# A change to a kernel

A Trainium2 kernel in raw Bass for eight cores. Each change is traced through the code before it is run; then its result is given, and at the end why.

## The inputs

The reference program's inputs, by name, type and shape, before any split over the cores:

~~~text
L0_attn_a_x: float32 [8, 2048, 1024]
L0_attn_a_Wq: float32 [1024, 1024]
L0_attn_a_Wk: float32 [1024, 1024]
L0_attn_a_Wv: float32 [1024, 1024]
L0_attn_b_norm1_w: float32 [1024]
L0_attn_b_Wq: float32 [1024, 1024]
L0_attn_b_Wk: float32 [1024, 1024]
L0_attn_b_Wv: float32 [1024, 1024]
L0_attn_b_beta_w: float32 [1024, 1]
L0_attn_b_beta_b: float32 [1]
L0_attn_b_Wo: float32 [1024, 1024]
L0_attn_b_alpha_logit: float32 [1024]
L0_attn_b_norm2_w: float32 [1024]
L0_attn_b_w_gate: float32 [1024, 2048]
L0_attn_b_w_up: float32 [1024, 2048]
L0_attn_b_w_down: float32 [2048, 1024]
L0_ffn_w_router: float32 [1024]
L0_ffn_W1: float32 [1024, 4096]
L0_ffn_b1: float32 [4096]
L0_ffn_W2: float32 [4096, 1024]
L0_ffn_b2: float32 [1024]
~~~

## The kernel

This version passes the check below. Parts that the changes do not touch are left out, as marked.

~~~python
import numpy as np
import ml_dtypes
from contextlib import ExitStack
import concourse.bass as bass
import concourse.mybir as mybir
from concourse.bass_utils import run_bass_kernel_spmd
F32 = mybir.dt.float32
BF16 = mybir.dt.bfloat16
I32 = mybir.dt.int32
AF = mybir.ActivationFunctionType
ALU = mybir.AluOpType
AX = mybir.AxisListType.X
BF = ml_dtypes.bfloat16
P = 128
B = 8
T = 2048
# ... lines 17 to 21 left out
NT = T // P
# ... lines 23 to 31 left out
def build_consts():
    c = {}
    c['ident16'] = np.eye(P, dtype=np.float32).astype(BF)
# ... lines 35 to 37 left out
    ii = np.arange(P)[None, :]
# ... lines 39 to 41 left out
    c['ones16'] = np.ones((P, 1), dtype=np.float32).astype(BF)
# ... lines 43 to 57 left out
SIGNALS = [
# ... lines 59 to 169 left out
    [('v0_gat5', 16), ('v1_gat5', 16)],
    [('v0_gat6', 16), ('v1_gat6', 16)],
    [('v0_gat7', 16), ('v1_gat7', 16)],
    [('v0_selt', 8), ('v1_selt', 8)],
    [('v0_selev', 8), ('v1_selev', 8)],
    [('v0_meta', 1), ('v1_meta', 1)],
    [('v0_h1mm', 72), ('v1_h1mm', 72)],
    [('v0_gelu', 72), ('v1_gelu', 72)],
    [('v0_h2mm', 64), ('v1_h2mm', 64)],
    [('v0_h2ev', 64), ('v1_h2ev', 64)],
    [('v0_scl', 8), ('v1_scl', 8)],
    [('v1_sadd', 128)],
    [('v0_xln', 16), ('v1_xln', 16)],
    [('v1_xst', 64)],
    [('v0_upd0', 64)],
    [('v0_upd1', 64)],
    [('ab_xst0', 16)],
    [('ab_xst1', 16)],
    [('ab_xst2', 16)],
    [('ab_xst3', 16)],
    [('zrow', 16)],
    [('v0_ldw1', 64), ('v1_ldw1', 64)],
    [('v0_ldw2', 64), ('v1_ldw2', 64)],
    [('v0_ldw2b', 16)],
    [('v0_ldr', 16), ('v1_ldr', 16)],
    [('v0_ldb2', 16), ('v1_ldb2', 16)],
# ... lines 196 to 201 stand in the diff
        self.nc = nc
        self.es = es
    def sb(self, name, shape, dtype):
        return self.es.enter_context(self.nc.sbuf_tensor(name, list(shape), dtype))
    def ps(self, name, shape, dtype=F32):
        return self.es.enter_context(self.nc.psum_tensor(name, list(shape), dtype))
def build_nc():
    consts = build_consts()
    nc = bass.Bass('TRN2', target_bir_lowering=False)
    x_all = nc.dram_tensor('x_all', [B, T, D], F32, kind='ExternalInput').ap()
    wD = {}
    for nm, shape in [('aWq', [D, D]), ('aWk', [D, D]), ('aWv', [D, D]), ('f_router', [1, D]), ('fW1', [D, FF]), ('fb1', [P, FF // P]), ('fW2', [FF, D]), ('fb2', [1, D]), ('b_n1', [P, D // P]), ('bWq', [D, D]), ('bWk', [D, D]), ('bWv', [D, D]), ('b_betaw', [P, D // P]), ('b_betab', [1, 1]), ('bWo', [D, D]), ('b_alpha', [P, D // P]), ('b_n2', [P, D // P]), ('b_gate', [D, HID]), ('b_up', [D, HID]), ('b_down', [HID, D])]:
        wD[nm] = nc.dram_tensor(nm, shape, F32, kind='ExternalInput').ap()
    cD = {}
    for nm, arr in consts.items():
        dt = BF16 if arr.dtype == BF else F32
        cD[nm] = nc.dram_tensor('c_' + nm, list(arr.shape), dt, kind='ExternalInput').ap()
    out = nc.dram_tensor('out', [T, D], F32, kind='ExternalOutput').ap()
    sel_dram = nc.dram_tensor('sel_dram', [T, SELW // 2], F32)
    y_dram = nc.dram_tensor('y_dram', [T, D], F32)
    upd_dram = nc.dram_tensor('upd_dram', [T // 2 + 1, D], F32)
    cD['zrow'] = nc.dram_tensor('c_zrow', [1, D], F32, kind='ExternalInput').ap()
    es = ExitStack()
    with es:
        b = Mem(nc, es)
        emit(b, consts, cD, wD, x_all, out, sel_dram, upd_dram, y_dram)
    return nc
def emit(b, consts, cD, wD, x_all, out, sel_dram, upd_dram, y_dram):
# ... lines 230 to 238 left out
    def sem(name):
        return handles[name]
    def at(name, count):
        return bases[name] + count
# ... lines 243 to 248 left out
    cS = {}
    for nm, arr in consts.items():
        dt = BF16 if arr.dtype == BF else F32
        cS[nm] = b.sb('cs_' + nm, arr.shape, dt)
# ... lines 253 to 276 left out
    m_rec, m_score, m_dot, m_a1, m_a2, m_red, m_nb, m_cum = (coef[:, k * NT:(k + 1) * NT] for k in range(8))
    arena = (nc.sbuf_base + 31) // 32 * 32
    def at_kib(name, shape, dtype, kib):
        return nc.alloc_sbuf_tensor_at(name, list(shape), dtype, offset=arena + int(kib * 1024))
    xfm16 = at_kib('xln_fm', (P, ND * T), BF16, 66)
    wg_buf = at_kib('wg_buf', (P, ND * D), BF16, 34)
    xb16 = at_kib('gate_prod', (P, 8192), BF16, 50)
    h_fm = at_kib('h_fm', (P, ND * T), BF16, 34)
    wu_buf = at_kib('wu_buf', (P, ND * D), BF16, 98)
    wd_buf = at_kib('wd_buf', (P, ND * D), BF16, 0)
    dot_scr = at_kib('dot_scr', (P, 2 * D), BF16, 116)
    m_rot = [at_kib('m_rot0', (P, D), BF16, 32), at_kib('m_rot1', (P, D), BF16, 134.25)]
    dot_scrs = [[dot_scr[:, 0:D], dot_scr[:, D:2 * D]], [m_rot[0][:, :], m_rot[1][:, :]]]
    r_bcs = [at_kib('r_bc', (P, D), F32, 120), at_kib('r_bc1', (P, D), F32, 130.25)]
    b2_bcs = [at_kib('b2_bc', (P, D), F32, 124), at_kib('b2_bc1', (P, D), F32, 52)]
    bwk = at_kib('bwk', (P, ND * D), BF16, 100)
    bwv = at_kib('bwv', (P, ND * D), BF16, 116)
    MOD_AT = [dict(xn=0, acc=0, sel_fm=34, w1=50, sel_tok=100, h1q=66, w2=84, sdg=100, cmp=108),
              dict(xn=122, acc=65, sel_fm=0, w1=16, sel_tok=97.5, h1q=34, w2=114, sdg=98, cmp=106)]
    MOD_SHAPE = dict(xn=((P, NT * SELW), BF16), acc=((P, 8 * D), F32), sel_fm=((P, ND * D), BF16), w1=((P, ND * D), BF16),
                     sel_tok=((P, 8 * SELW), BF16), h1q=((P, 8 * D), BF16), w2=((P, ND * D), BF16), sdg=((P, T), F32), cmp=((P, 2 * T), BF16))
    for at_ in MOD_AT:
        at_.update(onehot=at_['sdg'], rowv=at_['sdg'] + 4, prm=at_['sdg'] + 5)
    MOD_SHAPE.update(onehot=((P, NT * P), BF16), rowv=((P, 16 * NT), BF16), prm=((P, 18 * NT), F32))
    mod_buf = [{nm: at_kib(f'm{inv}_{nm}', (P, 4 * SELW) if (inv, nm) == (1, 'xn') else MOD_SHAPE[nm][0], MOD_SHAPE[nm][1], kib)
                for nm, kib in MOD_AT[inv].items()} for inv in range(2)]
# ... lines 303 to 308 stand in the diff
        pa = [es_ps.enter_context(nc.psum_tensor(f'{name}_a{i}', [P, 512], F32)) for i in range(6)]
        pr = es_ps.enter_context(nc.psum_tensor(f'{name}_r', [P, 1024], F32))
        es_ps.close()
        return pa, pr
    def fill_rows(g, inv):
        rows = mod_buf[inv]['xn'].bitcast(F32)[:, :].rearrange('p (tt e) -> p tt e', tt=mod_rows[inv])
        g.memset(rows[:, :, D // 2 + 1:SELW // 2], 0.0).then_inc(sem(f'v{inv}_xpad'), 1)
    def center_router(v, r_bc):
        v.tensor_reduce(out=m_red[:, 0:1], in_=r_bc[:, :], axis=AX, op=ALU.add)
        v.drain()
        v.tensor_scalar(out=m_red[:, 0:1], in0=m_red[:, 0:1], scalar1=-1.0 / D, scalar2=None, op0=ALU.mult)
        v.drain()
        v.tensor_scalar(out=r_bc[:, :], in0=r_bc[:, :], scalar1=m_red[:, 0:1], scalar2=None, op0=ALU.add)
        v.drain()
    def router_dot_tile(v, inv, tt, i):
        ii = v.scalar_tensor_tensor(out=dot_scrs[inv][i % 2], in0=x_tok[:, tt * D:(tt + 1) * D], scalar=1.0, in1=r_bcs[inv][:, :],
                                    op0=ALU.mult, op1=ALU.mult, accum_out=m_dot[:, tt:tt + 1])
        if i % 2 == 1:
            v.drain()
        return ii
    def emit_attn_a():
        wv32 = at_kib('wv32', (P, ND * D), F32, 0)
        y_fm = at_kib('y_fm', (P, ND * T), BF16, 0)
        wq16 = at_kib('wq16', (P, ND * D), BF16, 32)
        wk16 = at_kib('wk16', (P, ND * D), BF16, 64)
        x_last = at_kib('x_last', (P, 2 * D), F32, 48)
# ... lines 335 to 451 left out
        def attn_a_scalar(s):
            def stats(gi):
                js = [j for j in range(4) if 4 * (gi % 2) + j not in DVE_STATS]
                s.drain()
                for q, j in enumerate(js):
# ... lines 457 to 459 left out
                    s.activation(out=scr_s[:, q * D:(q + 1) * D], in_=x_tile(n), func=AF.Identity, scale=1.0 / (32.0 * D),
                                 accum_out=mv[:, 2 * n:2 * n + 1])
                s.drain()
                for q, j in enumerate(js):
                    n = 4 * gi + j
                    ii = s.activation(out=scr_s[:, q * D:(q + 1) * D], in_=x_tile(n), func=AF.Square, scale=-1.0 / 32.0,
                                      bias=mv[:, 2 * n:2 * n + 1], accum_out=mv[:, 2 * n + 1:2 * n + 2])
                ii.then_inc(sem('a_stat'), 1)
            def own_norm(tt):
# ... lines 469 to 471 left out
                s.activation(out=onmr[:, tt:tt + 1], in_=nmean[:, tt:tt + 1], func=AF.Identity, scale=orst[:, tt:tt + 1])
# ... lines 473 to 475 left out
                s.activation(out=ownln[:, :], in_=x_tile(B * tt), func=AF.Identity, scale=orst[:, tt:tt + 1],
                             bias=onmr[:, tt:tt + 1]).then_inc(sem('a_ownln'), 1)
            def z_scale(tt):
# ... lines 479 to 482 left out
                s.activation(out=z_of(tt), in_=x_tile(n), func=AF.Identity, scale=coef[:, n:n + 1]).then_inc(sem('a_z'), 1)
            def q_evict(tt):
# ... lines 485 to 487 left out
                for h in range(2):
                    ii = s.activation(out=x_tok[:, tt * D + h * 512:tt * D + (h + 1) * 512],
                                      in_=qps[:, h * 512:(h + 1) * 512], func=AF.Identity)
                ii.then_inc(sem('a_qev'), 1)
            for k, dt in enumerate((2, 3, 6, 7)):
# ... lines 493 to 496 left out
                ii = s.activation(out=scr_s[:, k % 3 * D:(k % 3 + 1) * D], in_=wv32[:, dt * D:(dt + 1) * D], func=AF.Identity,
                                  accum_out=wvs_col[:, dt:dt + 1])
# ... lines 499 to 510 left out
            for i in range(NT):
# ... lines 512 to 519 left out
                s.activation(out=scr_s[:, 0:D], in_=x_tok[:, tt * D:(tt + 1) * D], func=AF.Identity, scale=1.0 / (32.0 * D),
                             accum_out=ag2[:, 2 * tt:2 * tt + 1])
                s.drain()
                s.activation(out=scr_s[:, D:2 * D], in_=x_tok[:, tt * D:(tt + 1) * D], func=AF.Square, scale=-1.0 / 32.0,
                             bias=ag2[:, 2 * tt:2 * tt + 1], accum_out=ag2[:, 2 * tt + 1:2 * tt + 2]).then_inc(sem('a_tstat'), 1)
        @blk.tensor
        def attn_a_tensor(t):
# ... lines 527 to 546 left out
            def own_transpose(tt):
# ... lines 548 to 550 left out
                for dt in range(ND):
                    ii = t.transpose(out=trq[:, dt * P:(dt + 1) * P], in_=ownln[:, dt * P:(dt + 1) * P],
                                     identity=cS['ident16'][:, :])
# ... lines 554 to 567 left out
            def y_transpose(tt):
# ... lines 569 to 571 left out
                for dt in range(ND):
                    ii = t.transpose(out=try_[:, dt * P:(dt + 1) * P], in_=y16[:, dt * P:(dt + 1) * P],
                                     identity=cS['ident16'][:, :])
# ... lines 575 to 604 left out
        def attn_a_vector(v):
            for dt in (0, 1, 4, 5):
                if dt % 2 == 0:
                    v.wait_ge(sem(f'a_wv{dt // 2}'), at(f'a_wv{dt // 2}', 16))
                ii = v.tensor_reduce(out=wvs_col[:, dt:dt + 1], in_=wv32[:, dt * D:(dt + 1) * D], axis=AX, op=ALU.add)
            ii.then_inc(sem('a_wvsum_v'), 1)
            def tiles(gi):
                for j in range(4):
# ... lines 613 to 618 left out
                    v.scalar_tensor_tensor(out=scr_v[:, j % 2 * D:(j % 2 + 1) * D], in0=x_tile(n), scalar=1.0, in1=wvs_bc[:, :],
                                           op0=ALU.mult, op1=ALU.mult, accum_out=dotw[:, n:n + 1])
# ... lines 621 to 627 left out
            def coefs(gi):
                c0 = 4 * gi
                v.wait_ge(sem('a_stat'), at('a_stat', gi + 1))
                v.tensor_scalar(out=inv4[:, 0:4], in0=mv[:, 2 * c0 + 1:2 * c0 + 8:2], scalar1=1e-05, scalar2=None, op0=ALU.add)
                if gi % 2 == 0:
                    tt = gi // 2
                    v.tensor_scalar(out=nmean[:, tt:tt + 1], in0=mv[:, 2 * c0:2 * c0 + 1], scalar1=-1.0, scalar2=None, op0=ALU.mult)
                v.drain()
                v.reciprocal(out=inv8[:, c0:c0 + 4], in_=inv4[:, 0:4])
                v.drain()
                v.tensor_tensor(out=coef[:, c0:c0 + 4], in0=dotw[:, c0:c0 + 4], in1=inv8[:, c0:c0 + 4],
                                op=ALU.mult).then_inc(sem('a_coef'), 1)
                v.drain()
            def mean_term(tt):
                c0 = B * tt
                v.tensor_tensor(out=aw8[:, 0:B], in0=coef[:, c0:c0 + B], in1=cS['mean_scale'][:, :], op=ALU.mult)
                v.drain()
                v.scalar_tensor_tensor(out=aw8[:, B:2 * B], in0=mv[:, 2 * c0:2 * c0 + 16:2], scalar=1.0, in1=aw8[:, 0:B],
                                       op0=ALU.mult, op1=ALU.mult, accum_out=nbias[:, tt:tt + 1])
# ... lines 647 to 673 left out
            v.tensor_reduce(out=wvs_mean, in_=qps[:, :], axis=AX, op=ALU.add)
# ... lines 675 to 732 left out
    def xn_block(s, tb):
# ... lines 734 to 738 left out
        s.activation(out=rows.bitcast(F32)[:, :].rearrange('p (tt e) -> p tt e', tt=4)[:, :, 512], in_=m_score[:, 4 * tb:4 * tb + 4], func=AF.Identity)
        for tt in range(4 * tb, 4 * tb + 4):
            s.activation(out=rows[:, tt % 4 * SELW:tt % 4 * SELW + D], in_=x_tok[:, tt * D:(tt + 1) * D], func=AF.Identity,
# ... lines 742 to 778 left out
        for tt in range(lo, hi):
# ... lines 780 to 804 left out
    def h_transpose(t, tt):
# ... lines 806 to 808 left out
        for dt in range(ND):
            ii = t.transpose(out=htr[tt % 2][:, dt * P:(dt + 1) * P], in_=m_rot[tt % 2][:, dt * P:(dt + 1) * P],
                             identity=cS['ident16'][:, :])
# ... lines 812 to 818 left out
    def emit_mod(inv):
        V = f'v{inv}_'
        NQ4 = FF // D
        L = mod_buf[inv]
        xn, acc, sel_fm, sel_tok, h1q, w1, w2 = (L[k] for k in ('xn', 'acc', 'sel_fm', 'sel_tok', 'h1q', 'w1', 'w2'))
        sdg, cmp_ = L['sdg'], L['cmp']
        b2_bc = b2_bcs[inv]
        ups = [[(ft, a * 256, 256) for a in range(2) for ft in range(8)] + [(ft, 512, 512) for ft in range(8)]]
        ups += [[(ft, h * 512, 512) for h in range(2) for ft in range(8)] for q in range(1, NQ4)]
        up0 = [0, 24, 40, 56]
        downs = [[(rt, h) for rt in range(8) for h in range(2)] for q in range(NQ4)]
        if inv == 0:
            downs[2] = [(rt, h) for h in range(2) for rt in range(8)]
            downs[3] = [(rt, h) for h in range(2) for rt in range(4)] + [(rt, h) for rt in range(4, 8) for h in range(2)]
        row_done = [48 + max(u for u, (rt, h) in enumerate(downs[3]) if rt == r) + 1 for r in range(8)]
        mean_f = -32.0 if inv == 0 else -1.0
        selv = sel_dram.ap()
        xn32 = xn.bitcast(F32)
        meta_w = xn32[:, :].rearrange('p (tt e) -> p tt e', tt=mod_rows[inv])[:, :, 512]
        sel32 = sel_tok.bitcast(F32)
        sel_w = sel32[:, :].rearrange('p (c e) -> p c e', c=8)[:, :, 512]
        onehot, rowv, prm = L['onehot'], L['rowv'], L['prm']
        val_p, val_t = rowv[:, 0:8 * NT], rowv[:, 8 * NT:16 * NT]
        prm_oh, prm_ge = prm[:, 0:8 * NT], prm[:, 8 * NT:15 * NT]
        prm_pos, prm_col, prm_lane = (prm[:, (15 + k) * NT:(16 + k) * NT] for k in range(3))
        es_ps = ExitStack()
        bc = es_ps.enter_context(nc.psum_tensor(V + 'bc', [P, T], F32))
        rk = es_ps.enter_context(nc.psum_tensor(V + 'rk', [P, 512], F32))
        selps = [es_ps.enter_context(nc.psum_tensor(V + f'selps{i}', [P, D], BF16)) for i in range(2)]
        pos = es_ps.enter_context(nc.psum_tensor(V + 'pos', [P, 512], F32))
        es_ps.close()
        es_ps = ExitStack()
        h1ps = [es_ps.enter_context(nc.psum_tensor(V + f'h1ps{i}', [P, 512], F32)) for i in range(4)]
        h2ps = [es_ps.enter_context(nc.psum_tensor(V + f'h2ps{i}', [P, 512], F32)) for i in range(4)]
# ... lines 853 to 858 stand in the diff
            for c in range(8):
                g.indirect_dma_start(out=sel32[:, c * SELW // 2:(c + 1) * SELW // 2], out_offset=None, in_=selv,
                                     in_offset=bass.IndirectOffsetOnAxis(idx_sel[:, c:c + 1], axis=0), bounds_check=bc2_reg,
                                     oob_is_err=True).then_inc(sem(V + f'gat{c}'), 16)
            g.dma_start(out=w2[:, :].rearrange('p (k n) -> p k n', k=ND),
                        in_=wD['fW2'].rearrange('(k p) n -> p k n', p=P)[:, 0:ND, :]).then_inc(sem(V + 'ldw2'), 16)
            for q in range(1, NQ4):
                g.wait_ge(sem(V + 'h1mm'), at(V + 'h1mm', up0[q]))
                g.dma_start(out=w1[:, :].rearrange('p (k n) -> p k n', k=ND),
                            in_=wD['fW1'].rearrange('(k p) n -> p k n', p=P)[:, :, q * D:(q + 1) * D]).then_inc(sem(V + 'ldw1'), 16)
                if inv == 0 and q == 3:
                    for h in range(2):
                        g.wait_ge(sem(V + 'h2mm'), at(V + 'h2mm', 40 + 8 * h))
                        g.dma_start(out=w2[:, :].rearrange('p (k n) -> p k n', k=ND)[:, :, h * 512:(h + 1) * 512],
                                    in_=wD['fW2'].rearrange('(k p) n -> p k n', p=P)[:, q * ND:(q + 1) * ND, h * 512:(h + 1) * 512]).then_inc(sem((V + 'ldw2', V + 'ldw2b')[h]), 16)
                else:
                    g.wait_ge(sem(V + 'h2mm'), at(V + 'h2mm', 16 * q))
                    g.dma_start(out=w2[:, :].rearrange('p (k n) -> p k n', k=ND),
                                in_=wD['fW2'].rearrange('(k p) n -> p k n', p=P)[:, q * ND:(q + 1) * ND, :]).then_inc(sem(V + 'ldw2'), 16)
                if inv == 0 and q == 1:
                    g.dma_start(out=bwk[:, :].rearrange('p (k n) -> p k n', k=ND), in_=wD['bWk'].rearrange('(k p) n -> p k n', p=P)).then_inc(sem('ab_wk_ld'), 16)
                    g.dma_start(out=n1w, in_=wD['b_n1']).then_inc(sem('ab_vecs'), 16)
                    g.dma_start(out=n2w, in_=wD['b_n2']).then_inc(sem('ab_vecs'), 16)
                    g.dma_start(out=alph, in_=wD['b_alpha']).then_inc(sem('ab_vecs'), 16)
                    g.dma_start(out=btw, in_=wD['b_betaw']).then_inc(sem('ab_vecs'), 16)
                    g.dma_start(out=swv_tmp[0:1, 0:1], in_=wD['b_betab']).then_inc(sem('ab_vecs'), 16)
# ... lines 885 to 887 left out
            if inv == 0:
                g.wait_ge(sem('zrow'), at('zrow', 16))
                g.wait_ge(sem(V + 'gidx'), at(V + 'gidx', 1))
                for tt in range(NT):
# ... lines 892 to 896 left out
                    g.indirect_dma_start(out=x_tok[:, tt * D:(tt + 1) * D], out_offset=None, in_=upd_dram.ap()[0:1 + P * min(tt + 1, 8), :],
                                         in_offset=bass.IndirectOffsetOnAxis(idx_add[:, tt:tt + 1], axis=0), bounds_check=bcz_reg,
                                         oob_is_err=True, compute_op=ALU.add).then_inc(sem(xin(tt)), 16)
            else:
                g.wait_ge(sem(V + 'xst'), at(V + 'xst', 64))
                for rt in range(8):
                    g.wait_ge(sem(V + 'h2ev'), at(V + 'h2ev', 48 + 2 * rt + 2))
                    g.indirect_dma_start(out=out, out_offset=bass.IndirectOffsetOnAxis(idx_sel[:, rt:rt + 1], axis=0),
# ... lines 905 to 925 left out
                    s.wait_ge(sem(V + f'gat{c}'), at(V + f'gat{c}', 16))
                for j in range(4):
                    s.wait_ge(sem(V + 'xln'), at(V + 'xln', 4 * (j + 1)))
                    s.dma_start(out=dv[:, 4 * j:4 * j + 4, :], in_=xv[:, 4 * j:4 * j + 4, :]).then_inc(sem(V + 'xst'), 16)
        @blk.vector
        def mod_vector(v):
            if inv == 0:
                v.wait_ge(sem('a_tstat'), at('a_tstat', NT))
            else:
                v.memset(rk[:, 0:256], 0.0).then_inc(sem('v1_rkclr'), 1)
                v.wait_ge(sem('ab_m_lst'), at('ab_m_lst', 3))
            lo = 0 if inv == 0 else NT - 4
            v.drain()
            v.tensor_scalar(out=m_rec[:, lo:NT], in0=ag2[:, 2 * lo + 1::2], scalar1=1e-05, scalar2=None, op0=ALU.add)
            v.drain()
            v.reciprocal(out=m_rec[:, lo:NT], in_=m_rec[:, lo:NT]).then_inc(sem(V + 'inv'), 1)
            v.wait_ge(sem(V + 'rstd'), at(V + 'rstd', 1))
            v.drain()
            v.tensor_tensor(out=m_score[:, lo:NT], in0=m_dot[:, lo:NT], in1=st['rstd'][:, lo:NT], op=ALU.mult).then_inc(sem(V + 'score'), 1)
            v.scalar_tensor_tensor(out=st['nmr'][:, lo:NT], in0=ag2[:, 2 * lo::2], scalar=mean_f, in1=st['rstd'][:, lo:NT], op0=ALU.mult, op1=ALU.mult)
            v.tensor_scalar(out=st['rstd1'][:, lo:NT], in0=st['rstd'][:, lo:NT], scalar1=1.0, scalar2=None, op0=ALU.add).then_inc(sem(V + 'nmr'), 1)
            v.drain()
            if inv == 0:
                v.memset(rk[:, 0:256], 0.0)
            def score_diag(g):
                v.tensor_tensor(out=sdg[:, g * 512:(g + 1) * 512].rearrange('p (q t) -> p q t', q=4),
                                in0=cS['ident32'][:, :].unsqueeze(1).to_broadcast([P, 4, P]),
                                in1=m_score[:, 4 * g:4 * g + 4].unsqueeze(2).to_broadcast([P, 4, P]), op=ALU.mult).then_inc(sem(V + 'sdiag'), 1)
            def rank_step(J):
                v.wait_ge(sem(V + 'bc'), at(V + 'bc', 4 - J // 4))
                if J < NT - 2:
                    v.wait_ge(sem(V + 'rks'), at(V + 'rks', NT - 2 - J))
                c0 = J % 2 * T
# ... lines 959 to 965 stand in the diff
            def rank_late():
                for J in range(NT - 4, NT):
                    jl = J - (NT - 4)
                    v.tensor_scalar(out=cmp_late[:, jl * 12 * P:(jl + 1) * 12 * P], in0=rank_bc[:, 0:12 * P], scalar1=m_score[:, J:J + 1],
                                    scalar2=None, op0=ALU.is_ge, op1=ALU.add, accum_out=m_a1[:, J:J + 1]).then_inc(sem(V + 'cmp'), 1)
                v.wait_ge(sem(V + 'bc'), at(V + 'bc', 1))
                for J in range(NT - 4, NT):
                    jl = J - (NT - 4)
                    ii = v.scalar_tensor_tensor(out=cmp_[:, (4 * jl + jl) * P:(4 * jl + jl + 1) * P], in0=bc[:, J * P:(J + 1) * P],
                                                scalar=m_score[:, J:J + 1], in1=cS['mask_gt'][:, :], op0=ALU.is_ge, op1=ALU.mult,
                                                accum_out=m_a2[:, J:J + 1])
                    if jl > 0:
                        ii = v.tensor_scalar(out=cmp_[:, 4 * jl * P:(4 * jl + jl) * P], in0=bc[:, 12 * P:J * P], scalar1=m_score[:, J:J + 1],
                                             scalar2=None, op0=ALU.is_ge, op1=ALU.add, accum_out=m_rec[:, J:J + 1])
                    ii.then_inc(sem(V + 'cmp'), 1)
# ... lines 981 to 986 stand in the diff
                    v.wait_ge(sem(V + 'rks'), at(V + 'rks', NT))
                    v.tensor_reduce(out=m_red[:, :], in_=rk[:, 0:256].rearrange('p (j i) -> p i j', j=NT), axis=AX, op=ALU.add)
                else:
                    v.tensor_tensor(out=m_red[:, :], in0=m_a1[:, :], in1=m_a2[:, :], op=ALU.add)
                    v.drain()
                    v.tensor_tensor(out=m_red[:, NT - 3:NT], in0=m_red[:, NT - 3:NT], in1=m_rec[:, NT - 3:NT], op=ALU.add)
                    v.wait_ge(sem(V + 'rks'), at(V + 'rks', 1))
                    v.tensor_reduce(out=m_nb[:, :], in_=rk[:, 0:256].rearrange('p (j i) -> p i j', j=NT), axis=AX, op=ALU.add)
                    v.drain()
                    v.tensor_tensor(out=m_nb[:, :], in0=m_nb[:, :], in1=cS['nlater'][:, :], op=ALU.subtract)
                v.drain()
                v.scalar_tensor_tensor(out=m_flag[:, :], in0=m_red[:, :], scalar=-(T // 2), in1=m_nb[:, :], op0=ALU.add, op1=ALU.is_lt)
                v.drain()
                v.tensor_tensor_scan(out=m_cum[:, 1:NT], data0=cS['ones32'][:, 0:NT - 1], data1=m_flag[:, 0:NT - 1],
                                     initial=0.0, op0=ALU.mult, op1=ALU.add).then_inc(sem(V + 'flag'), 1)
                v.scalar_tensor_tensor(out=m_nb[:, :], in0=m_flag[:, :], scalar=0.0, in1=cS['tokbig'][:, :], op0=ALU.is_equal, op1=ALU.mult)
            def token_rows():
                perm = cS['perm']
                v.wait_ge(sem(V + 'pos'), at(V + 'pos', 1))
                v.drain()
                v.tensor_tensor(out=prm_pos, in0=pos[:, 0:NT], in1=m_nb[:, :], op=ALU.add)
                v.drain()
                v.tensor_tensor(out=prm_ge.rearrange('p (t k) -> p t k', t=NT), in0=prm_pos.unsqueeze(2).to_broadcast([P, NT, 7]),
                                in1=perm[:, 8:15].unsqueeze(1).to_broadcast([P, NT, 7]), op=ALU.is_ge)
                v.drain()
                v.tensor_reduce(out=prm_col, in_=prm_ge.rearrange('p (t k) -> p t k', t=NT), axis=AX, op=ALU.add)
                v.drain()
                v.scalar_tensor_tensor(out=prm_lane, in0=prm_col, scalar=-float(P), in1=prm_pos, op0=ALU.mult, op1=ALU.add)
                v.tensor_tensor(out=prm_oh.rearrange('p (t k) -> p t k', t=NT), in0=prm_col.unsqueeze(2).to_broadcast([P, NT, 8]),
# ... lines 1016 to 1024 left out
                v.tensor_copy(idx_sel[:, :], rk[:, 256:264]).then_inc(sem(V + 'rows'), 1)
                if inv == 0:
                    v.scalar_tensor_tensor(out=idx_add[:, :], in0=pos[:, 0:NT], scalar=1.0, in1=m_flag[:, :],
                                           op0=ALU.add, op1=ALU.mult).then_inc(sem(V + 'gidx'), 1)
            v.memset(m_cum[:, 0:1], 0.0)
            if inv == 0:
                v.memset(m_a1[:, NT - 1:NT], 0.0)
# ... lines 1032 to 1037 left out
            else:
                v.tensor_tensor(out=sdg[:, 0:512].rearrange('p (q t) -> p q t', q=4),
                                in0=cS['ident32'][:, :].unsqueeze(1).to_broadcast([P, 4, P]),
                                in1=m_score[:, NT - 4:NT].unsqueeze(2).to_broadcast([P, 4, P]), op=ALU.mult).then_inc(sem(V + 'sdiag'), 1)
# ... lines 1042 to 1066 left out
                                           op0=ALU.mult, op1=ALU.add).then_inc(sem(V + 'h2ev'), 1)
                if inv == 0 and m >= 55:
                    if m < 59:
                        norm_stats(v, m - 55)
                    if m == 58:
                        norm_group_roots(v, 0)
                    if m == 59:
                        norm_scales(v, 0)
                    if m == 61:
                        v.wait_ge(sem('ab_vecs'), at('ab_vecs', 80))
                    if m >= 61:
                        h_evict(v, m - 61)
            if inv == 0:
                h_evict(v, 3)
        @blk.scalar
        def mod_scalar(s):
            s.activation(out=onmr[:, 0:1], in_=cS['eps_ln'][:, :], func=AF.Sqrt)
            s.wait_ge(sem(V + 'inv'), at(V + 'inv', 1))
            lo = 0 if inv == 0 else NT - 4
            s.activation(out=st['rstd'][:, lo:NT], in_=m_rec[:, lo:NT], func=AF.Sqrt).then_inc(sem(V + 'rstd'), 1)
            if inv == 0:
                s.wait_ge(sem(V + 'score'), at(V + 'score', 1))
                s.activation(out=meta_w, in_=m_score[:, :], func=AF.Sigmoid)
                s.wait_ge(sem(V + 'nmr'), at(V + 'nmr', 1))
            else:
                xn_block(s, NT // 4 - 1)
# ... lines 1093 to 1098 stand in the diff
            s.wait_ge(sem('ld_fb1'), at('ld_fb1', 16))
            for q, u, ft, r0, w in ((q, u, *unit) for q in range(NQ4) for u, unit in enumerate(ups[q])):
                n = up0[q] + u
                if q == 1 and u == 8:
                    s.wait_ge(sem(V + 'meta'), at(V + 'meta', 1))
                    if inv == 1:
                        s.activation(out=w_sel[:, :], in_=m_rec[:, 0:8], func=AF.Sigmoid)
                        s.drain()
                s.wait_ge(sem(V + 'h1mm'), at(V + 'h1mm', n + 1))
                s.activation(out=h1q[:, ft * D + r0:ft * D + r0 + w], in_=h1ps[n % 4][:, 0:w], func=AF.Gelu_apprx_tanh,
                             bias=fb1_s[:, q * 8 + ft:q * 8 + ft + 1]).then_inc(sem(V + 'gelu'), 1)
                if q == 1 and u >= 8:
                    rt = u - 8
                    s.wait_ge(sem(V + 'h2ev'), at(V + 'h2ev', 2 * rt + 2))
                    s.activation(out=acc[:, rt * D:(rt + 1) * D], in_=acc[:, rt * D:(rt + 1) * D], func=AF.Identity,
                                 scale=w_sel[:, rt:rt + 1]).then_inc(sem(V + 'scl'), 1)
        @blk.tensor
        def mod_tensor(t):
            if inv == 0:
                t.wait_ge(sem('a_scan'), at('a_scan', ND))
            else:
                t.wait_ge(sem('ab_m_xadd'), at('ab_m_xadd', total('ab_m_xadd')))
            def score_rows(g):
                t.wait_ge(sem(V + 'sdiag'), at(V + 'sdiag', 4 - g))
                t.matmul(bc[:, g * 512:(g + 1) * 512], lhsT=cS['ones32'][:, :], rhs=sdg[:, g * 512:(g + 1) * 512],
                         start=True, stop=True).then_inc(sem(V + 'bc'), 1)
            def late_sums():
                t.wait_ge(sem('v1_rkclr'), at('v1_rkclr', 1))
                t.wait_ge(sem(V + 'cmp'), at(V + 'cmp', 12))
                for J in range(NT - 4):
                    for I in range(J + 1):
                        t.matmul(rk[:, J * 16 + I:J * 16 + I + 1], lhsT=cmp_early[:, (J * (J + 1) // 2 + I) * P:(J * (J + 1) // 2 + I + 1) * P],
                                 rhs=cS['ones16'][:, :], start=True, stop=True)
                t.wait_ge(sem(V + 'sdiag'), at(V + 'sdiag', 1))
                t.matmul(bc[:, 12 * P:T], lhsT=cS['ones32'][:, :], rhs=sdg[:, 0:512], start=True, stop=True).then_inc(sem(V + 'bc'), 1)
                for J in range(NT - 4, NT):
                    jl = J - (NT - 4)
                    t.wait_ge(sem(V + 'cmp'), at(V + 'cmp', J + 1))
                    for I in range(12):
                        t.matmul(rk[:, J * 16 + I:J * 16 + I + 1], lhsT=cmp_late[:, (jl * 12 + I) * P:(jl * 12 + I + 1) * P],
                                 rhs=cS['ones16'][:, :], start=True, stop=True)
                for J in range(NT - 4, NT):
                    jl = J - (NT - 4)
                    t.wait_ge(sem(V + 'cmp'), at(V + 'cmp', J + 5))
                    for I in range(jl + 1):
                        ii = t.matmul(rk[:, J * 16 + 12 + I:J * 16 + 13 + I], lhsT=cmp_[:, (4 * jl + I) * P:(4 * jl + I + 1) * P],
                                      rhs=cS['ones16'][:, :], start=True, stop=True)
                ii.then_inc(sem(V + 'rks'), 1)
            if inv == 0:
                score_rows(3)
            else:
                late_sums()
            for J in range(NT - 1, -1, -1) if inv == 0 else ():
                if J in (13, 11, 10):
# ... lines 1153 to 1162 stand in the diff
            for tt in range(NT):
                t.wait_ge(sem(V + 'oneh'), at(V + 'oneh', tt + 1))
                t.matmul(rk[:, 256:264], lhsT=onehot[:, tt * P:(tt + 1) * P], rhs=val_p[:, 8 * tt:8 * (tt + 1)], start=tt == 0, stop=False)
                ii = t.matmul(rk[:, 256:264], lhsT=onehot[:, tt * P:(tt + 1) * P], rhs=val_t[:, 8 * tt:8 * (tt + 1)],
                              start=False, stop=tt == NT - 1)
            ii.then_inc(sem(V + 'rowmm'), 1)
            def sel_transpose(c):
                t.wait_ge(sem(V + f'gat{c}'), at(V + f'gat{c}', 16))
                if c >= 2:
                    t.wait_ge(sem(V + 'selev'), at(V + 'selev', c - 1))
                for dt in range(ND):
                    ii = t.transpose(out=selps[c % 2][:, dt * P:(dt + 1) * P], in_=sel_tok[:, c * SELW + dt * P:c * SELW + (dt + 1) * P],
                                     identity=cS['ident16'][:, :])
                ii.then_inc(sem(V + 'selt'), 1)
            for c in range(2):
                sel_transpose(c)
            def up_units(q, us):
                for u in us:
                    ft, r0, w = ups[q][u]
                    n = up0[q] + u
                    if q == 0 and ft == 0:
                        t.wait_ge(sem(V + 'selev'), at(V + 'selev', (r0 + w) // P))
                    if n >= 4:
                        t.wait_ge(sem(V + 'gelu'), at(V + 'gelu', n - 3))
                    for dt in range(ND):
                        ii = t.matmul(h1ps[n % 4][:, 0:w], lhsT=w1[:, dt * D + ft * P:dt * D + (ft + 1) * P],
# ... lines 1189 to 1230 left out
    es_mtr.enter_context(nc.psum_tensor('ab_mpad', [P, T], F32))
# ... lines 1232 to 1235 left out
        for tt in range(lo, hi):
# ... lines 1237 to 1244 left out
    def m_group_root(s, lo, hi):
        s.wait_ge(sem('ab_m_ms'), at('ab_m_ms', (8, 12, 14, 15, 16).index(hi) + 1))
        s.activation(out=ab_rstd[:, lo:hi], in_=ab_ms[:, lo:hi], func=AF.Sqrt).then_inc(sem('ab_m_rstd'), 1)
        s.drain()
    def m_normalize(s, tt):
        if tt >= 2:
            s.wait_ge(sem('ab_m_htr'), at('ab_m_htr', tt - 1))
        s.activation(out=m_rot[tt % 2][:, :], in_=x_tok[:, tt * D:(tt + 1) * D], func=AF.Identity,
                     scale=ab_rstd[:, tt:tt + 1]).then_inc(sem('ab_m_hem'), 1)
    def m_transpose(t, tt):
# ... lines 1255 to 1257 left out
        for dt in range(ND):
            ii = t.transpose(out=mtr[tt % 2][:, dt * P:(dt + 1) * P], in_=m_rot[tt % 2][:, dt * P:(dt + 1) * P],
                             identity=cS['ident16'][:, :])
# ... lines 1261 to 1267 left out
    def emit_attnb():
        V = 'ab_'
# ... lines 1270 to 1340 left out
        place = {x: sum(side_of(*y) == side_of(*x) for y in order[:n]) for n, x in enumerate(order)}
# ... lines 1342 to 1374 left out
        def attn_b_vector(v):
# ... lines 1376 to 1421 left out
            for g in range(4):
                v.wait_ge(sem(V + 'dgmm'), at(V + 'dgmm', g + 1))
                for q in range(4):
                    k = 4 * g + q
                    v.scalar_tensor_tensor(out=inv_p[:, k * P:(k + 1) * P], in0=dgram[g][:, q * P:(q + 1) * P], scalar=1.0,
                                           in1=cS['ident32'][:, :], op0=ALU.mult, op1=ALU.mult, accum_out=ab_ss[:, k:k + 1])
# ... lines 1428 to 1441 left out
            for g, kind, lev in INV:
                cols = slice(g * 512, (g + 1) * 512)
                k = 6 * g + lev
                if kind == 'T':
                    v.wait_ge(sem(V + 'invT'), at(V + 'invT', g + 1))
                    v.tensor_copy(inv_pt, bank0h[:, :])
                    v.tensor_tensor(out=inv_mt[:, cols].rearrange('p (q t) -> p q t', q=4), in0=bank0h[:, :].rearrange('p (q t) -> p q t', q=4),
                                    in1=cS['ident16'][:, :].unsqueeze(1).to_broadcast([P, 4, P]), op=ALU.add).then_inc(sem(V + 'invTe'), 1)
# ... lines 1450 to 1497 left out
            for i in range(NT):
# ... lines 1499 to 1504 left out
                for tt in M_TILES.get(i, ((), ()))[0]:
# ... lines 1506 to 1523 left out
                for tt in M_TILES.get(i, ((), ()))[1]:
# ... lines 1525 to 1528 left out
        def attn_b_scalar(s):
            def h_tile(tt):
                for g, (lo, hi) in enumerate(NORM_GROUPS):
# ... lines 1532 to 1535 left out
                s.activation(out=m_rot[tt % 2][:, :], in_=x_tok[:, tt * D:(tt + 1) * D], func=AF.Identity,
                             scale=asc[:, tt:tt + 1], bias=bsc[:, tt:tt + 1]).then_inc(sem(V + 'hem'), 1)
            def k_evict(n):
                sb, c = divmod(n, ND)
                s.wait_ge(sem(V + 'kmm'), at(V + 'kmm', n + 1))
                s.activation(out=fm_sb(k_fm, sb, c), in_=pj[n % 4][:, :], func=AF.Identity).then_inc(sem(V + 'kev'), 1)
            def v_cast(n):
                g, c = divmod(n, ND)
                s.wait_ge(sem(V + 'vscan'), at(V + 'vscan', n + 1))
                s.activation(out=v_fm[:, c * T + g * 512:c * T + (g + 1) * 512], in_=v_scr[n % 2][:, :],
                             func=AF.Identity).then_inc(sem(V + 'vcast'), 1)
# ... lines 1547 to 1550 left out
            s.activation(out=btw16, in_=btw, func=AF.Identity).then_inc(sem(V + 'btw'), 1)
# ... lines 1552 to 1554 left out
            for g in range(4):
                for u in range(8):
# ... lines 1557 to 1559 left out
                    for tt in tile_at.get(8 * g + u, ()):
# ... lines 1561 to 1569 left out
            for n in range(64):
                s.wait_ge(sem(V + 'pmm'), at(V + 'pmm', n + 1))
                if n < 32:
                    tt, h = divmod(n, 2)
                    ii = s.activation(out=u_tok[:, tt * D + h * 512:tt * D + (h + 1) * 512], in_=pj[n % 4][:, :], func=AF.Identity,
                                      scale=ab_kn[:, tt:tt + 1])
                else:
                    sb, c = divmod(n - 32, ND)
                    ii = s.activation(out=fm_sb(q_fm, sb, c), in_=pj[n % 4][:, :], func=AF.Identity)
                ii.then_inc(sem(V + 'pev'), 1)
            def g_evict(I, j):
# ... lines 1581 to 1583 left out
                s.activation(out=g_tile(I, j)[:, lo:512], in_=bankG[:, lo:512], func=AF.Identity).then_inc(sem(V + 'tev0'), 1)
            def k_tok_evict(I, j):
                s.wait_ge(sem(V + 'tmm0'), at(V + 'tmm0', tile_no('k', I, j) + 1))
                s.activation(out=k_tok[:, j * D:(j + 1) * D], in_=mtr[0][:, :], func=AF.Identity).then_inc(sem(V + 'tev0'), 1)
            def s_evict(h, c):
                s.wait_ge(sem(V + 'tmm0'), at(V + 'tmm0', tile_no('s', h, c) + 1))
                s.activation(out=s_st[:, c * D + h * 512:c * D + (h + 1) * 512], in_=bankG[:, :], func=AF.Identity).then_inc(sem(V + 'tev0'), 1)
# ... lines 1591 to 1593 left out
            for i in range(NT):
# ... lines 1595 to 1597 left out
                for tt in M_TILES.get(i, ((), ()))[1]:
# ... lines 1599 to 1605 left out
                s.activation(out=u_tok[:, i * D + 512:(i + 1) * D], in_=w_ps(i, 1)[:, :], func=AF.Identity).then_inc(sem(V + 'uev1'), 1)
                s.wait_ge(sem(V + f'xrl{i % 4}'), at(V + f'xrl{i % 4}', 16 * (i // 4 + 1)))
                s.activation(out=x_tok[:, i * D:(i + 1) * D], in_=x_tok[:, i * D:(i + 1) * D], func=AF.Identity, scale=ab_s1[:, i:i + 1],
# ... lines 1609 to 1616 left out
                for tt in M_TILES.get(i + 1, ((), ()))[0]:
                    m_normalize(s, tt)
        @blk.tensor
        def attn_b_tensor(t):
# ... lines 1621 to 1691 left out
            def inv_piece(g, kind, lev):
# ... lines 1693 to 1695 left out
                if kind == 'T':
                    t.wait_ge(sem(V + 'P0'), at(V + 'P0', g + 1))
                    for q in range(4):
                        ii = t.transpose(out=bank0h[:, pt4[q]], in_=inv_p[:, blk4[q]], identity=cS['ident16'][:, :])
# ... lines 1700 to 1735 left out
            def k_turn(I, j):
                t.wait_ge(sem(V + 'tev0'), at(V + 'tev0', tile_no('k', I, j)))
                for dt in range(ND):
                    ii = t.transpose(out=mtr[0][:, dt * P:(dt + 1) * P], in_=fm_tile(k_fm, j, dt), identity=cS['ident16'][:, :])
# ... lines 1740 to 1806 left out
            for i in range(NT):
# ... lines 1808 to 1812 left out
                for tt in M_TILES.get(i, ((), ()))[0]:
# ... lines 1814 to 1820 left out
                for tt in M_TILES.get(i, ((), ()))[1]:
# ... lines 1822 to 1837 left out
    def emit_mlp():
        V = 'ab_'
# ... lines 1840 to 1842 left out
        def mlp_vector(v):
# ... lines 1844 to 1854 left out
            def block_scores(tb):
# ... lines 1856 to 1861 left out
                v.tensor_tensor(out=m_score[:, lo:hi], in0=m_dot[:, lo:hi], in1=st['rstd'][:, lo:hi], op=ALU.mult)
# ... lines 1863 to 1865 left out
                v.tensor_tensor(out=rank_bc[:, 12 * P:T].rearrange('p (q t) -> p q t', q=4),
                                in0=cS['ident32'][:, :].unsqueeze(1).to_broadcast([P, 4, P]),
                                in1=m_score[:, lo:hi].unsqueeze(2).to_broadcast([P, 4, P]), op=ALU.mult).then_inc(sem(V + 'm_sdiag'), 1)
            def rank_early(J):
                if J % 4 == 0:
                    v.wait_ge(sem(V + 'm_bcrow'), at(V + 'm_bcrow', J // 4 + 1))
                c0 = J * (J + 1) // 2 * P
                if J > 0:
                    v.tensor_scalar(out=cmp_early[:, c0:c0 + J * P], in0=rank_bc[:, 0:J * P], scalar1=m_score[:, J:J + 1],
                                    scalar2=None, op0=ALU.is_ge, op1=ALU.add, accum_out=m_a1[:, J:J + 1])
                v.scalar_tensor_tensor(out=cmp_early[:, c0 + J * P:c0 + (J + 1) * P], in0=rank_bc[:, J * P:(J + 1) * P], scalar=m_score[:, J:J + 1],
                                       in1=cS['mask_gt'][:, :], op0=ALU.is_ge, op1=ALU.mult, accum_out=m_a2[:, J:J + 1]).then_inc(sem('v1_cmp'), 1)
            v.memset(m_a1[:, 0:1], 0.0)
# ... lines 1879 to 1915 left out
        def mlp_scalar(s):
            m_group_root(s, 14, 15)
            m_normalize(s, 14)
            for fh in range(2):
                for tb in range(NTB):
                    gidx = fh * NTB + tb
                    for ft in range(ND):
# ... lines 1923 to 1930 left out
                        if fh == 1 and tb >= 1 and ft == 6:
                            s.wait_ge(sem(V + 'm_bc'), at(V + 'm_bc', tb))
                            s.activation(out=rank_bc[:, (tb - 1) * 512:tb * 512], in_=psA[3][:, 0:512], func=AF.Identity).then_inc(sem(V + 'm_bcrow'), 1)
# ... lines 1934 to 1936 left out
            for tt in range(NT - 4, NT - 1):
# ... lines 1938 to 1940 left out
                s.activation(out=gate_t[:, 3 * D:4 * D], in_=xt, func=AF.Identity, scale=1.0 / (32.0 * D), accum_out=mean)
                s.drain()
                s.activation(out=gate_t[:, 3 * D:4 * D], in_=xt, func=AF.Square, scale=-1.0 / 32.0, bias=mean, accum_out=var)
                s.drain()
                s.activation(out=mean, in_=mean, func=AF.Identity, scale=32.0).then_inc(sem(V + 'm_lst'), 1)
# ... lines 1946 to 2037 left out
def kernel(L0_attn_a_x, L0_attn_a_Wq, L0_attn_a_Wk, L0_attn_a_Wv, L0_attn_b_norm1_w, L0_attn_b_Wq, L0_attn_b_Wk, L0_attn_b_Wv, L0_attn_b_beta_w, L0_attn_b_beta_b, L0_attn_b_Wo, L0_attn_b_alpha_logit, L0_attn_b_norm2_w, L0_attn_b_w_gate, L0_attn_b_w_up, L0_attn_b_w_down, L0_ffn_w_router, L0_ffn_W1, L0_ffn_b1, L0_ffn_W2, L0_ffn_b2):
# ... lines 2039 to 2053 left out
    return np.stack([np.asarray(res.results[c]['out']) for c in range(B)], axis=0)
~~~

## The check

Each version is built for the chip and then run in the instruction-level simulator with its race detector on. The run must end, and the outputs must be finite and agree with the reference within bounds. A version can fail by a data race, a semaphore race, a deadlock, NaN or inf, wrong values, a read of memory that it has not written, or a refusal by the build. The simulator fills memory that was never written with NaN and refuses most reads of bytes that still belong to an earlier tile.

## Change 1, to the kernel above

~~~diff
--- before.py
+++ after.py
@@ -196,6 +196,8 @@
     [('ld_c', 224)],
     [('ld_fb1', 16)],
     [('ab_m_pow', 1)],
+    [('v0_bcrow', 4)],
+    [('v0_gcmp', 6)],
 ]
 class Mem:
     def __init__(self, nc, es):
@@ -303,6 +305,9 @@
     rank_bc = at_kib('rank_bc', (P, T), F32, 114)
     cmp_early = at_kib('cmp_early', (P, 78 * P), BF16, 66)
     cmp_late = at_kib('cmp_late', (P, 4 * 12 * P), BF16, 86)
+    rank_row0 = at_kib('rank_row0', (P, T), F32, 66)
+    pool_rows = ((8, 133.5, 2), (6, 131.25, 3), (4, 81.25, 3), (2, 128, 4), (0, 74, 4), (1, 77.75, 4))
+    cmp_pool = {J: at_kib(f'cmp_pool{J}', (P, (NT - 1 - J) * P), BF16, kib) for J, kib, _ in pool_rows}
     mod_rows = [NT, 4]
     def stage_psum(name):
         es_ps = ExitStack()
@@ -853,6 +858,11 @@
         es_ps.close()
         @blk.gpsimd
         def mod_gpsimd(g):
+            if inv == 0:
+                for J, _, groups in pool_rows:
+                    g.wait_ge(sem('v0_bcrow'), at('v0_bcrow', groups))
+                    g.tensor_scalar(out=cmp_pool[J][:, :], in0=rank_row0[:, (J + 1) * P:T], scalar1=m_score[:, J:J + 1],
+                                    scalar2=None, op0=ALU.is_le, op1=ALU.add, accum_out=m_a1[:, J:J + 1]).then_inc(sem('v0_gcmp'), 1)
             for j in range(4):
                 g.wait_ge(sem(V + f'xnst{j}'), at(V + f'xnst{j}', 64))
             g.wait_ge(sem(V + 'rows'), at(V + 'rows', 1))
@@ -959,7 +969,7 @@
                 n = T - (J + 1) * P
                 ii = v.scalar_tensor_tensor(out=cmp_[:, c0:c0 + P], in0=bc[:, J * P:(J + 1) * P], scalar=m_score[:, J:J + 1],
                                             in1=cS['mask_jlt'][:, :], op0=ALU.is_le, op1=ALU.mult, accum_out=m_a2[:, J:J + 1])
-                if n > 0:
+                if n > 0 and J not in cmp_pool:
                     ii = v.tensor_scalar(out=cmp_[:, c0 + P:c0 + P + n], in0=bc[:, (J + 1) * P:T], scalar1=m_score[:, J:J + 1],
                                          scalar2=None, op0=ALU.is_le, op1=ALU.add, accum_out=m_a1[:, J:J + 1])
                 ii.then_inc(sem(V + 'cmp'), 1)
@@ -981,6 +991,7 @@
             def rank_finish():
                 v.drain()
                 if inv == 0:
+                    v.wait_ge(sem('v0_gcmp'), at('v0_gcmp', len(pool_rows)))
                     v.tensor_tensor(out=m_nb[:, :], in0=m_a1[:, :], in1=m_a2[:, :], op=ALU.add)
                     v.drain()
                     v.tensor_tensor(out=m_nb[:, :], in0=m_nb[:, :], in1=cS['nlater'][:, :], op=ALU.subtract)
@@ -1093,6 +1104,11 @@
             for tt in range(NT if inv == 0 else 0):
                 s.activation(out=xn[:, tt * SELW:tt * SELW + D], in_=x_tok[:, tt * D:(tt + 1) * D], func=AF.Identity,
                              scale=st['rstd'][:, tt:tt + 1], bias=st['nmr'][:, tt:tt + 1]).then_inc(sem(V + 'xn'), 1)
+                if tt in (0, 3, 4, 6):
+                    k = (0, 3, 4, 6).index(tt)
+                    s.wait_ge(sem(V + 'bc'), at(V + 'bc', k + 1))
+                    s.activation(out=rank_row0[:, (3 - k) * 512:(4 - k) * 512], in_=bc[:, (3 - k) * 512:(4 - k) * 512],
+                                 func=AF.Identity).then_inc(sem('v0_bcrow'), 1)
             for tt in range(NT):
                 s.activation(out=x_tok[:, tt * D:(tt + 1) * D], in_=x_tok[:, tt * D:(tt + 1) * D], func=AF.Identity,
                              scale=st['rstd1'][:, tt:tt + 1], bias=st['nmr'][:, tt:tt + 1]).then_inc(sem(V + 'xln'), 1)
@@ -1153,10 +1169,18 @@
                     score_rows(2 - (13, 11, 10).index(J))
                 c0 = J % 2 * T
                 t.wait_ge(sem(V + 'cmp'), at(V + 'cmp', NT - J))
-                for I in range(J, NT):
+                for I in range(J, J + 1 if J in cmp_pool else NT):
                     ii = t.matmul(rk[:, J * 16 + I:J * 16 + I + 1], lhsT=cmp_[:, c0 + (I - J) * P:c0 + (I - J + 1) * P],
                                   rhs=cS['ones16'][:, :], start=True, stop=True)
-                ii.then_inc(sem(V + 'rks'), 1)
+                if J > 0:
+                    ii.then_inc(sem(V + 'rks'), 1)
+                for Jp in {7: (8,), 5: (6, 4), 3: (2,), 0: (0, 1)}.get(J, ()):
+                    t.wait_ge(sem('v0_gcmp'), at('v0_gcmp', (8, 6, 4, 2, 0, 1).index(Jp) + 1))
+                    for I in range(Jp + 1, NT):
+                        ii = t.matmul(rk[:, Jp * 16 + I:Jp * 16 + I + 1], lhsT=cmp_pool[Jp][:, (I - Jp - 1) * P:(I - Jp) * P],
+                                      rhs=cS['ones16'][:, :], start=True, stop=True)
+                if J == 0:
+                    ii.then_inc(sem(V + 'rks'), 1)
             t.wait_ge(sem(V + 'flag'), at(V + 'flag', 1))
             t.matmul(pos[:, 0:NT], lhsT=cS['mask_jlt'][:, :], rhs=m_flag[:, :], start=True, stop=False)
             t.matmul(pos[:, 0:NT], lhsT=cS['ones32'][:, :], rhs=m_cum[:, :], start=False, stop=True).then_inc(sem(V + 'pos'), 1)
~~~

### Trace

1. Hunks in order.
 - SIGNALS gains `v0_bcrow` (4) and `v0_gcmp` (6).
 - New SBUF views: `rank_row0` at 66 KiB and six `cmp_pool` tiles.
 - `mod_gpsimd` for inv 0 gets six `tensor_scalar` compares that write `cmp_pool[J]` and `m_a1` column J.
 - `rank_step` skips the wide vector compare for J in 8, 6, 4, 2, 0, 1.
 - `rank_finish` waits on `v0_gcmp`.
 - The scalar xn loop copies the four `bc` groups into `rank_row0`.
 - The tensor loop does one matmul for a pooled J, moves the pooled matmuls behind those of J=7, 5, 3 and 0 and moves J=0's `rks` increment.

2. Semaphore totals. The scalar increments `v0_bcrow` at tt 0, 3, 4, 6, which is 4. Gpsimd increments `v0_gcmp` six times. Both agree with SIGNALS. `rks` rises once for J=15..1 and once after the last pooled matmul of J=0, giving 16, so `at(V + 'rks', NT)` still stands. `cmp` still rises once per J, since `ii` is the diagonal operation when the wide one is skipped. Each new semaphore has one incrementing engine.

3. Which group does each count mean? Tensor issues `score_rows(3)` first, then `2 - index` at J=13, 11, 10, so groups come as 3, 2, 1, 0. The scalar at k waits `bc` ≥ k+1 and copies columns (3-k)*512 onward: k=0 reads 1536:2048 and k=3 reads 0:512. That agrees.

4. Does gpsimd read columns not yet copied? J=8 starts at 9*128=1152, in group 2, and waits for 2. J=6 starts at 896 and J=4 at 640, both in group 1, and wait for 3. J=2 starts at 384, J=0 at 128 and J=1 at 256, all in group 0, and wait for 4. Every column is written before its first read.

5. Sizes and places, in KiB.
 - `rank_row0` is 2048*4 bytes: 66 to 74.
 - J=0, 15 blocks of 256 B: 74 to 77.75. J=1: 77.75 to 81.25. J=4: 81.25 to 84.
 - J=2: 128 to 131.25. J=6: 131.25 to 133.5. J=8: 133.5 to 135.25.
 
 These touch each other without overlap. For inv 0, w1 ends at 66, w2 starts at 84, sdg is 100 to 108, cmp 108 to 116, `r_bc` 120 to 124 and `b2_bc` 124 to 128, all clear. The top stays below m_rot1's end at 136.25.

6. Overlaps in place but not in time. `h1q` covers 66 to 82. Its first write is the gelu, which waits on `h1mm`. The tensor queue reaches that matmul only after its `v0_gcmp` waits and pooled matmuls, and the Trainium skill's TensorE page says matmuls complete in program order. Gpsimd's reads of `rank_row0` precede the gcmp increments. So the later writer is ordered behind both readers.

 `r_bcs[1]` is 130.25 to 134.25, over pools 2, 6 and 8. Its load is left out. `bwv` (116 to 132) also shares bytes with it and serves the later attention, which suggests a late load, but the printed lines do not show it. m_rot1 over pool 8 is written in the inv 0 tail at the earliest, long after the rank.

7. Earlier owners. `wk16` lies at 64 to 80. The scalar's first write waits on `bc`, a matmul behind all of attention A on the tensor queue. That matmul waited on `sdiag` from the vector, so vector work there precedes it too. Other attention A buffers at 128 to 136 are in left-out lines; gpsimd's first write still follows scalar, tensor and vector through `bcrow`.

8. Can it deadlock? Tensor at J=7 waits for gcmp 1, which needs bcrow 2, which needs bc 2, issued at J=13. At J=5 it waits for gcmp 3, needing bc 3 from J=11. At J=3 it waits for gcmp 4, needing bc 4 from J=10. At J=0 it waits for 5 and then 6, with no further need. The scalar's xn loop has only the `bc` waits. The vector's `rank_step(J)` waits for rks ≥ 14-J, for J=6 eight, given by J=15..8 before the J=7 stall. No cycle appears. Gpsimd's `xnst` waits come after the compares, and no printed tensor or scalar wait in the rank needs them.

9. The `cmp_` slot. A pooled J writes only 128 columns and tensor reads only I=J from that slot. For J=7, `range(7, 16)` reads nine blocks that the vector still writes. Pooled matmuls for Jp=8 use I=9..15 and blocks 0..6 of a 7-block tile; for Jp=0, I=1..15 over 15 blocks. Every `rk` column J*16+I with I ≥ J is still written once with `start=True`.

10. `m_score` and `m_a1`. Gpsimd reads `m_score` after `bcrow`, and the scalar had waited on `score`. The `m_a1` columns 0, 1, 2, 4, 6, 8 belong to gpsimd and the others to vector. `rank_finish` waits for gcmp 6 before the add. The values are the same comparison, provided Identity copies exactly; the inv 1 path already copies scores through `func=AF.Identity` into `rank_bc` for the same test.

11. PSUM life of `bc`. `h1ps` reuses PSUM after `es_ps.close()`. Its matmuls follow gcmp 6, hence bcrow 4, hence all four scalar reads. No write to `bc` meets them unordered.

12. Concurrent reads. Scalar reads bank 3 of `bc` at tt=0 while vector's `rank_step(15)` may read bank 3: both wait only on `bc` ≥ 1. The PSUM page says that two engines reading one bank and quadrant collide on the chip. Nothing orders the two. Both are reads, so no bytes differ by order; whether the detector counts a read against a read is not shown.

13. Operand legality. Gpsimd operands are all in SBUF: `rank_row0` FP32, `m_score`, a BF16 output and an FP32 accumulator. No PSUM is touched. The Trainium skill describes the accumulator output for VectorE and does not say whether GpSimd takes `accum_out`, so a refusal remains possible.

14. Weighing. Counts, groups, slots and buffer lives close. The riskiest new access is the pooled tile read by tensor, closed by `t.wait_ge(sem('v0_gcmp'), ...)`. Residual doubts, in rank: the unordered ACT and DVE reads of one `bc` bank, then the gpsimd accumulator at build, then unseen users of 128 to 136 KiB. The forecast is a pass, with the bank conflict as the main alternative.

Verdict before the run: it passes the check (chance of passing: 64 in 100).

### Result

The version was refused by the build.

~~~text
AssertionError: tensor_scalar on nc.gpsimd: accum_out (TensorScalarCacheReduce) is a Vector-engine-only form (neuron-cc: NCC_IBIR766); use nc.vector.tensor_scalar
  line 229, in build_nc: emit(b, consts, cD, wD, x_all, out, sel_dram, upd_dram, y_dram)
  line 1253, in emit: emit_mod(0)
  line 859, in emit_mod: @blk.gpsimd
  line 864, in mod_gpsimd: g.tensor_scalar(out=cmp_pool[J][:, :], in0=rank_row0[:, (J + 1) * P:T], scalar1=m_score[:, J:J + 1],
~~~

## Trying a fix

Step 13 foresaw this refusal: line 864 gives gpsimd's `tensor_scalar` an `accum_out`, which the message reserves for the Vector engine. The accumulator's `op1` must go too, and six `m_a1` columns still need their sums before the addition; `rank_finish` can reduce `cmp_pool` on Vector, after its `v0_gcmp` wait and before `flag`.

~~~diff
--- before.py
+++ after.py
@@ -863,5 +863,5 @@
                     g.wait_ge(sem('v0_bcrow'), at('v0_bcrow', groups))
                     g.tensor_scalar(out=cmp_pool[J][:, :], in0=rank_row0[:, (J + 1) * P:T], scalar1=m_score[:, J:J + 1],
-                                    scalar2=None, op0=ALU.is_le, op1=ALU.add, accum_out=m_a1[:, J:J + 1]).then_inc(sem('v0_gcmp'), 1)
+                                    scalar2=None, op0=ALU.is_le).then_inc(sem('v0_gcmp'), 1)
             for j in range(4):
                 g.wait_ge(sem(V + f'xnst{j}'), at(V + f'xnst{j}', 64))
@@ -993,4 +993,7 @@
                 if inv == 0:
                     v.wait_ge(sem('v0_gcmp'), at('v0_gcmp', len(pool_rows)))
+                    for J in cmp_pool:
+                        v.tensor_reduce(out=m_a1[:, J:J + 1], in_=cmp_pool[J][:, :], axis=AX, op=ALU.add)
+                    v.drain()
                     v.tensor_tensor(out=m_nb[:, :], in0=m_a1[:, :], in1=m_a2[:, :], op=ALU.add)
                     v.drain()
~~~

Gpsimd keeps a plain compare, and the FP32 sums of its zeros and ones are exact. The new drain orders them before the addition. The later gelu over pools 0 and 1 follows `flag`, so it follows the reductions too. The remaining risks are another operand refusal on gpsimd and a likely early load of `r_bcs[1]` over pools 2, 6 and 8, whose lines are left out. A pass is more likely than not. Chance of passing: 66 in 100.

The patched version failed with a data race.

~~~text
PsumBankConflict: PSUM bank conflict (core 0): DVE READ(v0_bc) and the earlier Activation READ(v0_bc) both use PSUM bank 3, partitions 0-31, and nothing orders them: the earlier instruction is Activation instruction #329 and engine DVE is only synchronized with Activation instructions through #326. Two engines may not access one 2048-byte PSUM bank within the same 32-partition quadrant at the same time, reads included and whether or not their bytes overlap (here partitions 0-127 on Activation and 0-127 on DVE): the bank is one single-ported RAM per partition and the hardware does not arbitrate. On trn2 the NEFF runs to completion and NRT reports TRAINIUM_NC_ERROR_TYPE_PSUM_COLLISION (NRT_EXEC_COMPLETED_WITH_ERR, code 1004), a colliding read can return corrupted data and a colliding Activation or DVE write is mostly dropped; measured for every pairing of a PE write, an Activation read or write and a DVE read or write in one block, clean across quadrants and across banks. Order the two with a semaphore wait, or put them on different banks. (neuron-cc's scheduler fences such pairs, in a
~~~

### A second try, on top of the first

The first fault is gone: the version now builds, and the bank conflict that the refusal hid shows. It is the one named in step 12. After `v0_bc` reaches 1, the scalar's copy at tt=0 reads columns 1536:2048 of `bc`, which is bank 3, while `rank_step(15)` on DVE reads columns of the same bank; both wait only for `bc`. The added copies set this off, and the same slip recurs for banks 2, 1 and 0. A repair by waits has to order every DVE read of a bank against its copy. `rank_step(J)` reads only banks from J // 4 up, and those are copied once `v0_bcrow` reaches 4 - J // 4, so one wait there covers all four banks. The message is cut after its remark on the scheduler.

~~~diff
--- before.py
+++ after.py
@@ -964,4 +964,5 @@
             def rank_step(J):
                 v.wait_ge(sem(V + 'bc'), at(V + 'bc', 4 - J // 4))
+                v.wait_ge(sem('v0_bcrow'), at('v0_bcrow', 4 - J // 4))
                 if J < NT - 2:
                     v.wait_ge(sem(V + 'rks'), at(V + 'rks', NT - 2 - J))
~~~

Each copy now precedes every DVE read of its bank. No cycle arises: the copies need only `bc`, whose groups come at J=13, 11 and 10, before vector needs them at J=11, 7 and 3, and the scalar's xn loop has no other wait. The added count never exceeds the total of 4. The main remaining risk is a left-out owner of 128 to 136 KiB, likely the `r_bcs[1]` load, which the check may not have reached yet. Chance of passing: 77 in 100.

The patched version passed the check.

The pass confirms the pair of tries; the version was not run on a chip. The new wait cures the bank conflict by ordering each DVE read of a bank behind its copy, and gives up their overlap. The first try's `tensor_reduce` calls hand six row sums back to Vector as separate work. Both forecasts guessed at a left-out `r_bcs[1]` load; the check reported no fault from one. Besides pools 0 and 1, `h1q` (66 to 82) also covers part of pool 4.

## Why change 1 failed

The rule that decides the case comes from the message: the accumulating form of `tensor_scalar` belongs to the Vector engine alone. Before the change these compares ran as `v.tensor_scalar`, where it is allowed. The compare itself is accepted on Pool.

The second rule is that of step 12: two engines may not read one PSUM bank and quadrant unordered. Before the change no scalar copy read `bc` in the rank.

On a chip. The build refuses this version, so no program exists and nothing reaches a chip.

The trace in hindsight. Step 13 met the deciding operand and left it open as a possible refusal. The Trainium skill's advanced-details page lists the per-partition accumulator for fused tensor-scalar and reduce under "DVE Details", which pointed to the answer. In the printed kernel every `accum_out` sits on a `v.` or `s.` call, and the only Pool compute printed is `g.memset`.

Step 14 is the false step: it forecast a pass, named the pooled tile read as the riskiest access, and ranked this doubt behind the reads of step 12, although a refusal by the build comes before any race can be seen.

Step 12's suspicion was borne out once the refusal was gone: the check does count a read against a read, and it named bank 3. The groups, block sizes and semaphore values of steps 2 to 5 and 8 hold.

To carry over. When a vector `tensor_scalar` is moved to Pool, check each optional output, `accum_out` first, against what that engine's form accepts; if it must go, find another producer for the sum that later code reads. When a copy out of PSUM is added, order it against every other engine's access to the same bank and quadrant, reads included.
